# Vision transformer block: patch embedding, layer norm, attention, quantised feed-forward

A Trainium2 kernel in raw Bass, and a series of changes to it. Each change is traced through the code, then its result is given.

A setup Block loads and folds the weights. The token Block then walks 14 grid rows: sync loads pixels into two slots of `x_t`, scalar and tensor reorder, transpose and embed each patch, vector adds the bias and takes `bn_stats`, and gpsimd derives the layer-norm factors and stores rows to `h_dram` and `xn_dram`. The last row is normalised and stored at the start of the attention Block. That Block runs a software pipeline over 128 images in which each step handles neighbouring images `d`, `a`, `b`, `c`, `e` at different stages, sharing eight PSUM banks. Each engine has its own program, and within a Block counted semaphores order every hand-over between engines and every reuse of a slot or bank.

## The inputs

The reference program's inputs, by name, type and shape:

~~~text
x: float32 [128, 224, 224, 3]
cls_tok: float32 [1, 1, 192]
L0_tok_W: float32 [3840, 192]
L0_tok_b: float32 [192]
L0_attn_Wq: float32 [192, 192]
L0_attn_Wk: float32 [192, 192]
L0_attn_Wv: float32 [192, 192]
L0_attn_Wo: float32 [192, 192]
L0_attn_anchor_w: float32 [6, 32, 6]
L0_attn_anchors: float32 [6, 6]
L0_attn_lam: float32 [6]
L0_ffn_weight_t: int8 [192, 192]
L0_ffn_bias: float32 [192]
~~~

## The kernel

This version passes the check below. Parts that the changes do not touch are left out, as marked.

~~~python
from contextlib import ExitStack
import concourse.bass as bass
from concourse import mybir
F32 = mybir.dt.float32
F32R = mybir.dt.float32r
BF16 = mybir.dt.bfloat16
I8 = mybir.dt.int8
ALU = mybir.AluOpType
ACT = mybir.ActivationFunctionType
AX_X = mybir.AxisListType.X
B, IMG, CH = 128, 224, 3
PT = 16
G = IMG // PT
HR = PT // 2
D = 192
H, HD = 6, 32
HG = H // 2
NTOK = G * G + 1
TP = NTOK + 1
TC = TP // 2
DC = D // 2
DA = 128
DB = D - DA
BIAS_LO = 96
NF = HR * PT
OW = HG * (HD + 1)
EA = 6
LN_EPS = 1e-5
SCALE = HD ** -0.5
ACT_INV = 50.0
EFF = 0.02 * 0.01
MAGIC = 12582912.0
GROUPS = 5
INTERIOR, LEFT, RIGHT = range(3)
Q, K, V, O = range(4)
class At:
    def __init__(self, k, r, mod):
        self.k, self.r, self.mod = k, r, mod
    def plus(self, j):
        return At(self.k, self.r + j, self.mod)
    @property
    def fixed(self):
        return isinstance(self.k, int)
    @property
# ... lines 45 to 51 left out
    def reuses(self, slots):
        return not self.fixed or self.n >= slots
    def count(self, per, more):
        return self.k * (self.mod * per) + (self.r * per + more)
# ... lines 56 to 59 left out
def vit_block(nc, x, cls_tok, tok_w, tok_b, wq, wk, wv, wo, anchor_w, anchors, lam, ffn_w, ffn_b, out):
    h_dram = nc.dram_tensor("h_scratch", (B, TP, D), F32).ap()
    xn_dram = nc.dram_tensor("xn_scratch", (B, TP, D), F32).ap()
    x_rows = x.rearrange("b (t r) w c -> t b (r w c)", r=PT)
    with ExitStack() as ctx:
        def sb(name, shape, dt=F32, where=ctx):
            return where.enter_context(nc.sbuf_tensor(name, shape, dt))
        def sem(name):
            return ctx.enter_context(nc.semaphore(name))
        banks = [ctx.enter_context(nc.psum_tensor(f"bank{i}", [128, 512], F32)) for i in range(8)]
# ... lines 70 to 85 left out
        with ExitStack() as attention:
            build_attention(nc, locals())
def norm_factors(nc, link, st, v, half):
    link(nc.gpsimd.tensor_tensor(v[0], st[:, :, 1], st[:, :, 4], ALU.add))
    link(nc.gpsimd.tensor_tensor(v[1], st[:, :, 1], st[:, :, 4], ALU.subtract))
    link(nc.gpsimd.tensor_tensor(v[2], st[:, :, 2], st[:, :, 5], ALU.add))
    link(nc.gpsimd.tensor_tensor(v[3], v[1], v[1], ALU.mult))
    link(nc.gpsimd.tensor_scalar(v[4], v[2], 1.0 / D, LN_EPS, ALU.mult, ALU.add))
    link(nc.gpsimd.tensor_scalar(v[5], v[3], 0.25, 0.0, ALU.mult, ALU.add))
    link(nc.gpsimd.tensor_tensor(v[4], v[4], v[5], ALU.add))
    link(nc.gpsimd.tensor_tensor(v[6], v[4], half, ALU.pow))
    link(nc.gpsimd.tensor_scalar(v[7], v[0], -0.5, 0.0, ALU.mult, ALU.add))
def build_tokens(nc, s):
    (ctx, tokens, sb, sem, banks, ident, wa_hi, wa_lo, wb, wb_key, wo_hi, wo_lo, ffn_w_bf, ffn_bias, minus_half,
     h_dram, xn_dram, x_rows) = (
        s[n] for n in ("ctx", "tokens", "sb", "sem", "banks", "ident", "wa_hi", "wa_lo", "wb", "wb_key", "wo_hi",
                       "wo_lo", "ffn_w_bf", "ffn_bias", "minus_half", "h_dram", "xn_dram", "x_rows"))
    h_t, xn_t, stats, ln = (s[n] for n in ("h_t", "xn_t", "stats", "ln"))
    e_t = sb("e_t", [NF, 2, 2, 3, CH, 2, D], F32R, tokens)
    x_t = sb("x_t", [B, 2, PT * IMG * CH], F32, tokens)
    tok_bias = sb("tok_bias", [B, D], F32, tokens)
    x_landed = [sem(f"x_landed{i}") for i in range(2)]
    w_landed = sem("w_landed")
    small_landed = sem("small_landed")
    biases_landed = sem("biases_landed")
    cls_landed = sem("cls_landed")
    pads_stored = sem("pads_stored")
    zeroed = sem("zeroed")
    zeros_made = sem("zeros_made")
    ident_made = sem("ident_made")
    masks_made = sem("masks_made")
    crops_summed = sem("crops_summed")
# ... lines 118 to 127 left out
    with ExitStack() as setup:
# ... lines 129 to 143 left out
        SETS = ((0, 0), (0, 1), (1, 0))
        EDGE = (1, 1)
        bias = slice(DB, DB + 1)
        def parts(rh, part, col):
            return (e_t[:, rh, part, col, :, i, :] for i in range(2))
        def colours(ap):
            return ap.rearrange("p (c d) -> p c d", c=CH)
# ... lines 151 to 154 left out
        def weight(i, chunk, dst, p0, p1):
            src = banks[i][p0:p1, chunk * D:(chunk + 1) * D]
            dst = dst[p0:p1, i, :]
            return (src, dst) if i == V else (by_group(src), grouped(dst))
        with nc.Block() as block:
            @block.sync
            def _(sp):
                def load(dst, src, landed=small_landed):
                    sp.dma_start(dst, src).then_inc(landed, 16)
                sp.dma_start(raw[:, :, :, :].rearrange("p a g n -> p a (g n)"),
                             s["tok_w"].rearrange("(a p g) d -> p a (g d)", a=2, p=NF)).then_inc(w_landed, 16)
                for i, w in enumerate(("wq", "wk", "wv", "wo")):
                    by_half = s[w].rearrange("(a p) n -> p a n", p=DC)
                    load(w_raw[:, i, :, 0:D], by_half)
                    if i != O:
                        load(w_raw[:, i, :, D:DA + 2 * DB], by_half[:, :, DA:D])
                load(aw_row[bias], s["anchor_w"].rearrange("h d e -> (h d e)").rearrange("(o n) -> o n", o=1))
                load(an_row[bias], s["anchors"].rearrange("h e -> (h e)").rearrange("(o n) -> o n", o=1))
                load(lam_row[bias], s["lam"].rearrange("(o n) -> o n", o=1))
                load(ffn_raw[:].bitcast(mybir.dt.int32), s["ffn_w"].rearrange("(a p) n -> p a n", p=DC))
                sp.dma_start(x_t[:, 0, :], x_rows[0]).then_inc(x_landed[0], 16)
                load(tok_bias[:], s["tok_b"].rearrange("(o n) -> o n", o=1).broadcast_to([B, D]), biases_landed)
                load(ffn_bias[:], s["ffn_b"].rearrange("(o n) -> o n", o=1).broadcast_to([TC, D]), biases_landed)
                sp.wait_ge(biases_landed, 32)
            @block.gpsimd
            def _(pool):
                pool.memset(ident[:], 0.0).then_inc(zeroed, 1)
                pool.wait_ge(zeroed, 1)
                pool.affine_select(out=ident[:], in_=ident[:], compare_op=ALU.not_equal, fill=1.0, base=0,
                                   pattern=[[-1, 128]], channel_multiplier=1).then_inc(ident_made, 1)
                pool.memset(minus_half[:], -0.5).then_inc(ident_made, 1)
                rh, part = EDGE
                w = [raw[:, rh, g, :] for g in range(GROUPS)]
                pool.wait_ge(w_landed, 16)
                pool.wait_ge(masks_made, 2)
                nc.gpsimd.tensor_tensor(edge_sum[:, 0, :], w[0], w[2], ALU.add).then_inc(edge_made, 1)
                nc.gpsimd.tensor_tensor(edge_sum[:, 1, :], w[0], w[4], ALU.add).then_inc(edge_made, 1)
                nc.gpsimd.tensor_scalar(edge_sum[:, 2, :], w[4], m_left[:, 0:1], None, ALU.mult).then_inc(edge_made, 1)
                nc.gpsimd.tensor_scalar(edge_sum[:, 3, :], w[2], m_right[:, 0:1], None, ALU.mult).then_inc(edge_made, 1)
                pool.wait_ge(edge_made, 4)
                for col, (a, b) in ((INTERIOR, (edge_sum[:, 0, :], w[4])),
                                    (LEFT, (edge_sum[:, 0, :], edge_sum[:, 2, :])),
                                    (RIGHT, (edge_sum[:, 1, :], edge_sum[:, 3, :]))):
                    nc.gpsimd.tensor_tensor(edge[:, col, :], a, b, ALU.add).then_inc(edge_full, 1)
                pool.wait_ge(small_landed, 16 * (7 + 4))
                pool.wait_ge(edge_full, 3)
                nc.gpsimd.tensor_tensor(aw_row[bias], aw_row[bias],
                                        an_row[bias].unsqueeze(2).broadcast_to([1, H, HD, EA]), ALU.mult)\
                    .then_inc(bias_step, 1)
                pool.wait_ge(bias_step, 1)
                for col in range(3):
                    hi, lo = parts(rh, part, col)
                    pool.wait_ge(edge_high, col + 1)
                    nc.gpsimd.tensor_tensor(lo, colours(edge[:, col, :]), hi.bitcast(F32), ALU.subtract)\
                        .then_inc(edge_made, 1)
            @block.tensor
            def _(pe):
                pe.wait_ge(ident_made, 2)
                pe.wait_ge(small_landed, 16 * (7 + 4))
                for i in range(4):
                    for ic in range(2):
                        for oc in range(2):
                            rows = slice(ic * DA, (ic + 1) * DA) if i != O else slice(ic * DC, (ic + 1) * DC)
                            last = pe.transpose(banks[i][0:DA if i != O else DC, ic * D + oc * DC:ic * D + (oc + 1) * DC],
                                                w_raw[:, i, oc, rows], ident[0:DC, 0:DC])
                last.then_inc(w_turned, 1)
# ... lines 221 to 243 left out
                high_parts(2)
            @block.vector
            def _(dve):
                dve.wait_ge(ident_made, 2)
                diag = ident[:, :].rearrange("p (a b) -> p a b", b=PT)
                for mask, cols in ((m_right, slice(0, HR)), (m_left, slice(HR, PT))):
                    nc.vector.tensor_reduce(out=mask[:], in_=diag[:, :, cols], axis=mybir.AxisListType.XY,
                                            op=ALU.add).then_inc(masks_made, 1)
                dve.wait_ge(masks_made, 2)
                dve.wait_ge(w_landed, 16)
                def complete(n, summed):
                    def add(j, a, b):
                        nc.vector.tensor_tensor(total[j], a, b, ALU.add).then_inc(crops_summed, 1)
                    rh, part = SETS[n]
                    w = [raw[:, rh, g, :] for g in range(GROUPS)]
                    total = [sums[:, j, :] for j in range(4)]
                    left_kept, right_kept = w[1], w[3]
                    if n:
                        dve.wait_ge(full_made, 3 * n)
                    if not part:
                        add(0, w[1], w[2])
                        add(1, w[3], w[4])
                        summed += 2
                        dve.wait_ge(crops_summed, summed)
                        left_kept, right_kept = total[0], total[1]
                    add(2, w[0], left_kept)
                    add(3, w[0], right_kept)
                    summed += 2
                    dve.wait_ge(crops_summed, summed)
                    out = [full[:, n % 2, col, :] for col in range(3)]
                    nc.vector.tensor_tensor(out[INTERIOR], total[2], right_kept, ALU.add).then_inc(full_made, 1)
                    nc.vector.scalar_tensor_tensor(out=out[LEFT], in0=right_kept, scalar=m_left[:, 0:1],
                                                   in1=total[2], op0=ALU.mult, op1=ALU.add).then_inc(full_made, 1)
                    nc.vector.scalar_tensor_tensor(out=out[RIGHT], in0=left_kept, scalar=m_right[:, 0:1],
                                                   in1=total[3], op0=ALU.mult, op1=ALU.add).then_inc(full_made, 1)
                    return summed
                def low_parts(n):
                    for col in range(3):
                        dve.wait_ge(high_copied, 3 * n + col + 1)
                        hi, lo = parts(*SETS[n], col)
                        nc.vector.tensor_tensor(lo, colours(full[:, n % 2, col, :]), hi.bitcast(F32),
                                                ALU.subtract).then_inc(prep, 1)
                def low(dst, src, hi, i):
                    if i == K:
# ... lines 288 to 307 left out
                dve.wait_ge(bias_step, 1)
                nc.vector.tensor_reduce(out=kb_row[bias], in_=aw_row[bias], axis=AX_X, op=ALU.add).then_inc(bias_step, 1)
                dve.wait_ge(bias_step, 2)
                nc.vector.tensor_tensor(kb_row[bias], kb_row[bias], lam_row[bias].unsqueeze(2).broadcast_to([1, H, HD]),
                                        ALU.mult).then_inc(bias_step, 1)
                low_parts(2)
                dve.wait_ge(bias_step, 3)
# ... lines 315 to 318 left out
                nc.vector.tensor_tensor(grouped(wb_key[BIAS_LO:BIAS_LO + 1, :]), key_bias,
                                        grouped(wb_key[bias, :]).bitcast(F32), ALU.subtract).then_inc(bias_step, 1)
    x_p = sb("x_p", [B, 2, 2, CH, NF], F32, tokens)
    xt_hi = sb("xt_hi", [NF, 2, 6, B], F32R, tokens)
# ... lines 323 to 337 left out
    def token_bank(p):
        return banks[4 + p]
    def rows(eng, step):
# ... lines 341 to 345 left out
        for t in range(G - 2, G):
            step(At(0, t, 2))
    def kept_rows(t, rh):
        return int(t.fixed and ((rh == 0 and t.n == 0) or (rh == 1 and t.n == G - 1)))
    LN_PER = 10
    with nc.Block() as block:
        @block.sync
        def _(sp):
            def step(t):
                if t.fixed and t.n == 0:
                    return
                if t.fixed and t.n == 1:
                    sp.wait_ge(cls_landed, 16)
                if t.reuses(2):
                    sp.wait_ge(reordered, t.count(G, -G))
                sp.dma_start(x_t[:, t.slot, :], x_rows[t.n]).then_inc(x_landed[t.slot], 16)
            rows(sp, step)
# ... lines 363 to 383 left out
            def step(t):
                for j in range(G):
                    p = j % 2
                    pe.wait_ge(reordered, t.count(G, j + 1))
                    if not (t.fixed and t.n == 0 and j < 2):
                        pe.wait_ge(lo_made, t.count(G, j - 1))
                    for c in range(6):
                        rh, ch = c // 3, c % 3
                        last = pe.transpose(turned_bank(p, rh)[:, ch * B:(ch + 1) * B],
                                            x_p[:, p, rh, ch, :], ident[:])
                    last.then_inc(turned, 1)
                    if j > 0:
                        embed(t, j - 1)
                    elif not (t.fixed and t.n == 0):
                        embed(t.plus(-1), G - 1)
                if t.fixed and t.n == G - 1:
                    embed(t, G - 1)
            rows(pe, step)
        @block.scalar
        def _(act):
# ... lines 404 to 413 left out
            def step(t):
                act.wait_ge(x_landed[t.slot], t.landed(16))
                pix = x_t[:, t.slot, :].rearrange("b (r g c k) -> b g k r c", r=PT, g=G, c=PT)
                for j in range(G):
                    p = j % 2
                    if not (t.fixed and t.n == 0 and j < 2):
                        act.wait_ge(turned, t.count(G, j - 1))
                    for rh in range(2):
                        last = nc.scalar.activation(x_p[:, p, rh, :, :].rearrange("b k (r c) -> b k r c", c=PT),
                                                    pix[:, j, :, rh * HR:(rh + 1) * HR, :], ACT.Copy)
                    last.then_inc(reordered, 1)
                    if j > 0:
                        high_part(t, j - 1)
                    elif not (t.fixed and t.n == 0):
                        high_part(t.plus(-1), G - 1)
                if t.fixed and t.n == G - 1:
                    high_part(t, G - 1)
            rows(act, step)
        @block.vector
        def _(dve):
            nc.vector.memset(h_t[:, 1, G, :], 0.0).then_inc(zeros_made, 1)
            def token_low(t, j):
                dve.wait_ge(embedded, t.count(G, j + 1))
                nc.vector.tensor_tensor(low_sum[:, j % 2, :], token_bank(j % 2)[:, D:2 * D], tok_bias[:],
                                        ALU.add).then_inc(low_made, 1)
            def token(t, j):
                if j == 0 and not (t.fixed and t.n < 2):
                    dve.wait_ge(h_stored[t.slot], t.before(16))
                    dve.wait_ge(ln_step, t.count(LN_PER, -LN_PER))
                dve.wait_ge(low_made, t.count(G, j + 1))
                nc.vector.tensor_tensor(h_t[:, t.slot, j, :], token_bank(j % 2)[:, 0:D], low_sum[:, j % 2, :],
                                        ALU.add).then_inc(h_made, 1)
            def measure(t, j):
                dve.wait_ge(h_made, t.count(G, j + 1))
                nc.vector.bn_stats(stats[:, t.slot, j, :], h_t[:, t.slot, j, :]).then_inc(stats_made, 1)
            def step(t):
                for j in range(G):
                    p = j % 2
                    if t.fixed and t.n == 0 and j == 2:
                        dve.wait_ge(cls_landed, 16)
                        nc.vector.bn_stats(stats[:, 0, G, :], h_t[:, 0, G, :])
                    dve.wait_ge(hi_made, t.count(G, j + 1))
                    if not (t.fixed and t.n == 0 and j < 2):
                        dve.wait_ge(embedded, t.count(G, j - 1))
                    for rh in range(2):
                        hi = xt_hi[:, p, 3 * rh:3 * rh + 3, :].bitcast(F32)
                        last = nc.vector.tensor_tensor(xt_lo[:, p, 3 * rh:3 * rh + 3, :],
                                                       turned_bank(p, rh)[:, 0:3 * B].rearrange("p (c b) -> p c b", b=B),
                                                       hi, ALU.subtract)
                    last.then_inc(lo_made, 1)
                    if j > 0:
                        token_low(t, j - 1)
                        if j > 1:
                            measure(t, j - 2)
                        token(t, j - 1)
                    elif not (t.fixed and t.n == 0):
                        token_low(t.plus(-1), G - 1)
                        measure(t.plus(-1), G - 2)
                        token(t.plus(-1), G - 1)
                        measure(t.plus(-1), G - 1)
                if t.fixed and t.n == G - 1:
                    token_low(t, G - 1)
                    measure(t, G - 2)
                    token(t, G - 1)
                    measure(t, G - 1)
            rows(dve, step)
        @block.gpsimd
        def _(pool):
            pool.dma_start(h_t[:, 0, G, :], s["cls_tok"][0, 0:1, :].broadcast_to([B, D])).then_inc(cls_landed, 16)
            pool.wait_ge(zeros_made, 1)
            pool.dma_start(h_dram[:, NTOK, :], h_t[:, 1, G, :]).then_inc(pads_stored, 16)
            pool.dma_start(xn_dram[:, NTOK, :], h_t[:, 1, G, :]).then_inc(pads_stored, 16)
            def step(t):
                if t.fixed and t.n == G - 1:
                    return
                first = t.fixed and t.n == 0
                T = G + 1 if first else G
                p = t.slot
                pool.wait_ge(stats_made, t.count(G, G))
                st = stats[:, p, 0:T, :]
                v = [ln[:, p, i, 0:T] for i in range(8)]
                at = [0]
                def link(ins):
                    at[0] += 1
                    ins.then_inc(ln_step, 1)
                    pool.wait_ge(ln_step, t.count(LN_PER, at[0]))
                    pool.sem_inc(passed, 1)
                norm_factors(nc, link, st, v, minus_half[:, 0:T])
                if not first:
                    pool.wait_ge(xn_stored, t.count(16, 16))
                    pool.sem_inc(passed, 1)
                for j in range(T):
                    last = nc.gpsimd.tensor_scalar(xn_t[:, j, :], h_t[:, p, j, :], ln[:, p, 7, j:j + 1],
                                                   ln[:, p, 6, j:j + 1], ALU.add, ALU.mult)
                last.then_inc(ln_step, 1)
                pool.wait_ge(ln_step, t.count(LN_PER, LN_PER))
                pool.sem_inc(passed, 1)
                if first:
                    pool.dma_start(h_dram[:, 0, :], h_t[:, 0, G, :]).then_inc(cls_landed, 16)
                    pool.dma_start(xn_dram[:, 0, :], xn_t[:, G, :]).then_inc(xn_stored, 16)
                at_token = t.n * G + 1
                pool.dma_start(h_dram[:, bass.ds(at_token, G), :], h_t[:, p, 0:G, :]).then_inc(h_stored[p], 16)
                pool.dma_start(xn_dram[:, bass.ds(at_token, G), :], xn_t[:, 0:G, :]).then_inc(xn_stored, 16)
            rows(pool, step)
            pool.wait_ge(pads_stored, 32)
            pool.wait_ge(cls_landed, 32)
            for p in range(2):
                pool.wait_ge(h_stored[p], 16 * (G // 2 - p))
            pool.wait_ge(xn_stored, 16 * G)
def build_attention(nc, s):
    (ctx, attention, sb, sem, banks, ident, wa_hi, wa_lo, wb, wb_key, wo_hi, wo_lo, ffn_w_bf, ffn_bias, minus_half,
     h_dram, xn_dram, out) = (
        s[n] for n in ("ctx", "attention", "sb", "sem", "banks", "ident", "wa_hi", "wa_lo", "wb", "wb_key", "wo_hi",
                       "wo_lo", "ffn_w_bf", "ffn_bias", "minus_half", "h_dram", "xn_dram", "out"))
    h_t, xn_t, stats, ln = (s[n] for n in ("h_t", "xn_t", "stats", "ln"))
    NS = 3
    ST = 3 * HD
    def tile(name, shape, dt=F32):
# ... lines 532 to 559 left out
    S_BANK, T_BANK, O_BANK, MISC = banks[0:2], banks[2:4], banks[4], banks[5:8]
    def wide(bank, parts):
        return bank[0:parts, 0:2 * TP].rearrange("p (a n) -> p a n", a=2)
# ... lines 563 to 585 left out
    LAST = (G - 1) % 2
# ... lines 587 to 596 left out
    with nc.Block() as block:
        @block.sync
        def _(sp):
# ... lines 600 to 608 left out
            def step(i):
                d, a, b, e, ahead = i.plus(2), i.plus(1), i, i.plus(-2), i.plus(3)
                if i.fixed and i.n == -2:
                    load_xn(d)
                if ahead.within(B):
                    load_xn(ahead)
                if b.within(B):
                    if b.reuses(NS):
                        sp.wait_ge(h1_done, b.count(1, 1 - NS))
                    sp.dma_start(h_in[:, b.slot, :, :], h_dram[b.n].rearrange("(c p) d -> p c d", p=TC))\
                        .then_inc(h_landed[b.slot], 16)
                if d.within(B):
                    if d.reuses(NS):
                        sp.wait_ge(st_done, d.count(H, H - H * NS))
                    sp.wait_ge(qhi_done, d.count(1, 1))
                    stack(d, q_st, 0, q_hi)
                    stack(d, q_st, 1, q_hi)
                    sp.wait_ge(qlo_done, d.count(1, 1))
                    stack(d, q_st, 2, q_lo)
                    sp.wait_ge(khi_done, d.count(1, 1))
                    stack(d, k_st, 0, k_hi)
                    stack(d, k_st, 2, k_hi)
                    sp.wait_ge(klo_done, d.count(1, 1))
                    stack(d, k_st, 1, k_lo)
                if a.within(B):
                    sp.wait_ge(mrow_done, a.count(1, 1))
                    sp.dma_start(q_st[ST:ST + 2, a.slot, :, :].bitcast(F32), max_rows[:, a.slot, :].bitcast(F32)).then_inc(max_landed[a.slot], 16)
                if e.within(B):
                    sp.wait_ge(y_done, e.count(1, 1))
                    sp.dma_start(out[e.n, 0:TC, :], y[:, e.slot, 0, :]).then_inc(y_stored[e.slot], 16)
                    sp.dma_start(out[e.n, TC:NTOK, :], y[0:NTOK - TC, e.slot, 1, :]).then_inc(y_stored[e.slot], 16)
            sp.dma_start(h_dram[:, (G - 1) * G + 1:NTOK, :], h_t[:, LAST, 0:G, :]).then_inc(last_row_stored, 16)
            sp.wait_ge(last_row_xn, G)
            sp.dma_start(xn_dram[:, (G - 1) * G + 1:NTOK, :], xn_t[:, 0:G, :]).then_inc(last_row_stored, 16)
# ... lines 643 to 647 left out
        def _(pe):
# ... lines 649 to 654 left out
            def products(n, w, out_cols, tokens):
# ... lines 656 to 658 left out
                return ((wa_hi[:, w, out_cols], xa_hi), (wa_lo[:, w, out_cols], xa_hi),
                        (wa_hi[:, w, out_cols], xa_lo), (wb[:, w, out_cols], x_hi[:, n.slot, 1, tokens]),
                        (rest, x_lo[0:kk, n.slot, 1, tokens]))
            def project_wide(bank, n, w):
                for g in range(2):
                    pairs = products(n, w, slice(g * DC, (g + 1) * DC), slice(0, TP))
                    for i, (weights, inputs) in enumerate(pairs):
                        last = pe.matmul(bank[0:DC, g * TP:(g + 1) * TP], weights, inputs, start=i == 0,
                                         stop=i == len(pairs) - 1)
                return last
# ... lines 669 to 695 left out
            def score_t(n, h):
                if h == 0:
                    pe.wait_ge(max_landed[n.slot], n.landed(16))
                if n.reuses(1) or h >= 2:
                    pe.wait_ge(exp_done, n.count(H, h - 1))
                for c in range(2):
                    last = pe.matmul(T_BANK[h % 2][0:TC, c * TP:(c + 1) * TP],
                                     k_st[:, n.slot, h, c * TC:(c + 1) * TC], q_st[:, n.slot, h, :],
                                     start=True, stop=True)
                last.then_inc(st_done, 1)
            def attend(n, h):
                pe.wait_ge(exp_done, n.count(H, h + 1))
                if h == 0:
                    pe.wait_ge(v_done, n.count(1, 1))
                    if n.reuses(1):
                        pe.wait_ge(norm_done, n.count(1, 0))
                g, j = h // HG, h % HG
                for kc in range(2):
                    kk = TC if kc == 0 else NTOK - TC
                    last = pe.matmul(O_BANK[0:OW, g * TP:(g + 1) * TP],
                                     vals[0:kk, n.slot, kc, g, j * OW:(j + 1) * OW],
                                     probs[0:kk, h % NS, kc, :],
                                     start=j == 0 and kc == 0, stop=j == HG - 1 and kc == 1)
                last.then_inc(av_done, 1)
# ... lines 720 to 726 left out
            def step(i):
                d, a, b, c, e = (i.plus(j) for j in (2, 1, 0, -1, -2))
                has_d, has_a, has_b, has_c, has_e = (n.within(B) for n in (d, a, b, c, e))
                if has_d:
                    pe.wait_ge(xn_landed[d.slot], d.landed(32))
                    if d.reuses(1):
                        pe.wait_ge(khi_done, d.count(1, 0))
                        pe.wait_ge(klo_done, d.count(1, 0))
                    turn(MISC[0], xn_in, d, DA).then_inc(xt_done, 1)
                if has_a:
                    score(a, 0)
# ... lines 738 to 742 left out
                if has_a:
                    if e.plus(-1).within(B):
                        pe.wait_ge(y_done, e.count(1, 0))
                    project_values(MISC[1], a).then_inc(vp_done, 1)
                    score(a, 2)
                if has_b:
                    score_t(b, 1)
                if has_c:
                    pe.wait_ge(norm_done, c.count(1, 1))
                    if has_b:
                        pe.wait_ge(mrow_done, b.count(1, 1))
                    turn(MISC[2], att, c, DC).then_inc(at_done, 1)
                if has_a:
                    score(a, 3)
                if has_b:
                    attend(b, 0)
                if has_a:
                    score(a, 4)
                if has_d:
                    pe.wait_ge(xhi_done, d.count(1, 1))
                    pe.wait_ge(xlo_done, d.count(1, 1))
                    project_wide(MISC[0], d, Q).then_inc(qp_done, 1)
                if has_e:
                    pe.wait_ge(quant_done, e.count(2, 2))
                    if has_a:
                        pe.wait_ge(v_done, a.count(1, 1))
                    turn(MISC[1], qx, e, DC).then_inc(qt_done, 1)
                if has_b:
                    score_t(b, 2)
                if has_a:
                    score(a, 5)
                if has_b:
                    attend(b, 1)
                    score_t(b, 3)
                if has_e:
                    pe.wait_ge(qxt_done, e.count(1, 1))
                    for cc in range(2):
                        for ic in range(2):
                            last = pe.matmul(MISC[1][0:TC, cc * D:(cc + 1) * D],
                                             qx_t[:, e.slot, ic, cc * TC:(cc + 1) * TC], ffn_w_bf[:, ic, :],
                                             start=ic == 0, stop=ic == 1)
                    last.then_inc(ff_done, 1)
                if has_d:
                    pe.wait_ge(qhi_done, d.count(1, 1))
                    pe.wait_ge(qlo_done, d.count(1, 1))
                    project_wide(MISC[0], d, K).then_inc(kp_done, 1)
                if has_c:
                    pe.wait_ge(ahi_done, c.count(1, 1))
                    pe.wait_ge(alo_done, c.count(1, 1))
                    project_output(MISC[2], c).then_inc(op_done, 1)
                if has_b:
                    score_t(b, 4)
                    attend(b, 2)
                    score_t(b, 5)
                if has_a:
                    pe.wait_ge(mpart_done, a.count(2, 2))
                    if has_c:
                        pe.wait_ge(h1_done, c.count(1, 1))
                    for cc in range(2):
                        last = pe.transpose(MISC[2][0:2 * H, cc * TC:(cc + 1) * TC],
                                            max_parts[:, a.slot, cc, :].bitcast(F32), ident[0:TC, 0:TC])
                    last.then_inc(mt_done, 1)
# ... lines 805 to 811 left out
        def _(act):
# ... lines 813 to 819 left out
            def step(i):
                d, a, b, c, e = (i.plus(j) for j in (2, 1, 0, -1, -2))
                has_d, has_a, has_b, has_c, has_e = (n.within(B) for n in (d, a, b, c, e))
                if has_c:
                    act.wait_ge(av_done, c.count(H, H))
                    if c.reuses(NS):
                        act.wait_ge(back_done, c.count(1, 1 - NS))
                    copy(o_t[:, c.slot, :, :], wide(O_BANK, OW), ot_done)
                if has_d:
                    act.wait_ge(xt_done, d.count(1, 1))
                    if d.reuses(NS):
                        act.wait_ge(vp_done, d.count(1, 1 - NS))
                    copy(x_hi[:, d.slot, :, :], wide(MISC[0], DA), xhi_done)
                if has_b:
                    exps(b, 0)
                if has_a:
                    act.wait_ge(vp_done, a.count(1, 1))
                    if a.reuses(NS):
                        act.wait_ge(av_done, a.count(H, H - H * NS))
                    for cc in range(2):
                        last = nc.scalar.activation(
                            vals[:, a.slot, cc, :, :].rearrange("p g (j w) -> p g j w", j=HG)[:, :, :, 0:HD],
                            MISC[1][0:TC, cc * D:(cc + 1) * D].rearrange("p (g j d) -> p g j d", g=2, j=HG), ACT.Copy)
                    last.then_inc(v_done, 1)
                if has_b:
                    exps(b, 1)
                if has_c:
                    act.wait_ge(at_done, c.count(1, 1))
                    if c.reuses(NS):
                        act.wait_ge(op_done, c.count(1, 1 - NS))
                    copy(a_hi[:, c.slot, :, :], wide(MISC[2], DC), ahi_done)
                if has_d:
                    act.wait_ge(qp_done, d.count(1, 1))
                    if d.reuses(NS):
                        act.wait_ge(stacked[d.slot], d.before(96))
                    copy(q_hi[:, d.slot, :, :], wide(MISC[0], DC), qhi_done)
                if has_e:
                    act.wait_ge(qt_done, e.count(1, 1))
                    if e.reuses(NS):
                        act.wait_ge(ff_done, e.count(1, 1 - NS))
                    copy(qx_t[:, e.slot, :, :], wide(MISC[1], DC), qxt_done, bias=-MAGIC)
                if has_b:
                    exps(b, 2)
                    exps(b, 3)
                if has_d:
                    act.wait_ge(kp_done, d.count(1, 1))
                    copy(k_hi[:, d.slot, :, :], wide(MISC[0], DC), khi_done)
                if has_b:
                    exps(b, 4)
                    exps(b, 5)
                if has_a:
                    act.wait_ge(mt_done, a.count(1, 1))
                    if a.reuses(NS):
                        act.wait_ge(max_landed[a.slot], a.before(16))
                    copy(max_rows[:, a.slot, :], MISC[2][0:2 * H, 0:TP], mrow_done)
            images(act, step)
        @block.vector
        def _(dve):
            def low_part(dst, bank, hi, done):
                nc.vector.tensor_tensor(dst, wide(bank, DC), hi.bitcast(F32), ALU.subtract).then_inc(done, 1)
            def maxima(n, h):
                dve.wait_ge(scored, n.count(H, h + 1))
                if h == 0 and n.reuses(NS):
                    dve.wait_ge(mpart_done, n.count(2, 2 - 2 * NS))
                nc.vector.tensor_reduce(out=neg_max[:, n.slot, :, h], in_=wide(S_BANK[h % 2], TC)[:, :, 0:NTOK],
                                        axis=AX_X, op=ALU.max, negate=True).then_inc(max_done, 1)
            def step(i):
                d, a, b, c, e = (i.plus(j) for j in (2, 1, 0, -1, -2))
                has_d, has_a, has_b, has_c, has_e = (n.within(B) for n in (d, a, b, c, e))
                if has_a:
                    maxima(a, 0)
                if has_c:
                    dve.wait_ge(back_done, c.count(1, 1))
# ... lines 893 to 895 left out
                    dve.wait_ge(sum_done, c.count(1, 1))
                    if c.reuses(NS):
                        dve.wait_ge(at_done, c.count(1, 1 - NS))
                    nc.vector.tensor_tensor(att[:, c.slot, :, :].rearrange("p c (g j d) -> p (c g) j d", g=2, j=HG),
                                            heads[:, :, 0:HG * HD].rearrange("p q (j d) -> p q j d", j=HG),
                                            inv.unsqueeze(3).broadcast_to([TC, 4, HG, HD]),
                                            ALU.mult).then_inc(norm_done, 1)
                if has_a:
                    maxima(a, 1)
                if has_d:
                    dve.wait_ge(xhi_done, d.count(1, 1))
                    if d.reuses(NS):
                        dve.wait_ge(vp_done, d.count(1, 1 - NS))
                    for ic, rows_in in enumerate((DA, DB)):
                        last = nc.vector.tensor_tensor(x_lo[0:rows_in, d.slot, ic, :], wide(MISC[0], rows_in)[:, ic, :],
                                                       x_hi[0:rows_in, d.slot, ic, :].bitcast(F32), ALU.subtract)
                    last.then_inc(xlo_done, 1)
                if has_a:
                    maxima(a, 2)
                if has_e:
                    dve.wait_ge(ln2_step, e.count(LN2_PER, LN2_PER))
                    nc.vector.tensor_scalar(qx[:, e.slot, :, :], qx[:, e.slot, :, :], ACT_INV, MAGIC, ALU.mult,
                                            ALU.add).then_inc(quant_done, 1)
                if has_a:
                    maxima(a, 3)
                if has_e:
                    dve.wait_ge(quant_done, e.count(2, 1))
                    nc.vector.tensor_scalar(qx[:, e.slot, :, :], qx[:, e.slot, :, :], MAGIC + 127.0, MAGIC - 128.0,
                                            ALU.min, ALU.max).then_inc(quant_done, 1)
                if has_c:
                    dve.wait_ge(ahi_done, c.count(1, 1))
                    if c.reuses(NS):
                        dve.wait_ge(op_done, c.count(1, 1 - NS))
                    low_part(a_lo[:, c.slot, :, :], MISC[2], a_hi[:, c.slot, :, :], alo_done)
                if has_a:
                    maxima(a, 4)
                if has_d:
                    dve.wait_ge(qhi_done, d.count(1, 1))
                    if d.reuses(NS):
                        dve.wait_ge(stacked[d.slot], d.before(96))
                    low_part(q_lo[:, d.slot, :, :], MISC[0], q_hi[:, d.slot, :, :], qlo_done)
                if has_a:
# ... lines 938 to 943 left out
                    nc.vector.tensor_tensor(max_parts[:, a.slot, :, H:2 * H], neg_max[:, a.slot, :, :],
                                            max_parts[:, a.slot, :, 0:H].bitcast(F32), ALU.subtract)                        .then_inc(mpart_done, 1)
                if has_e:
                    dve.wait_ge(ff_done, e.count(1, 1))
# ... lines 948 to 950 left out
                    nc.vector.scalar_tensor_tensor(out=y[:, e.slot, :, :], in0=rows(MISC[1]), scalar=EFF,
                                                   in1=hb[:, e.slot, :, :], op0=ALU.mult, op1=ALU.add)                        .then_inc(y_done, 1)
                if has_d:
                    dve.wait_ge(khi_done, d.count(1, 1))
                    low_part(k_lo[:, d.slot, :, :], MISC[0], k_hi[:, d.slot, :, :], klo_done)
                if has_c:
# ... lines 957 to 960 left out
                    nc.vector.tensor_tensor(h1[:, c.slot, :, :], rows(MISC[2]), h_in[:, c.slot, :, :],
                                            ALU.add).then_inc(h1_done, 1)
                    dve.wait_ge(h1_done, c.count(1, 1))
                    for cc in range(2):
# ... lines 965 to 972 left out
            for j in range(G):
                nc.vector.tensor_scalar(xn_t[:, j, :], h_t[:, LAST, j, :], ln[:, LAST, 7, j:j + 1],
                                        ln[:, LAST, 6, j:j + 1], ALU.add, ALU.mult).then_inc(last_row_xn, 1)
            nc.vector.memset(k_st[ST:ST + 2, :, :, :].bitcast(F32), 1.0).then_inc(consts, 1)
            nc.vector.memset(x_lo[DB:BIAS_LO + 1, :, 1, :].bitcast(F32), 1.0).then_inc(consts, 1)
            images(dve, step)
        @block.gpsimd
        def _(pool):
            def step(i):
                c = i.plus(-1)
                if not c.within(B):
                    return
                pool.wait_ge(st2_done, c.count(1, 1))
                st = st2[:, c.slot, :, :]
                v = [ln2[:, c.slot, j, :] for j in range(9)]
                at = [0]
                def link(ins):
                    at[0] += 1
                    ins.then_inc(ln2_step, 1)
                    pool.wait_ge(ln2_step, c.count(LN2_PER, at[0]))
                    pool.sem_inc(passed, 1)
                norm_factors(nc, link, st, v, minus_half[0:TC, 0:2])
                if c.reuses(NS):
                    pool.wait_ge(qt_done, c.count(1, 1 - NS))
                    pool.sem_inc(passed, 1)
                for cc in range(2):
                    nc.gpsimd.tensor_scalar(qx[:, c.slot, cc, :], h1[:, c.slot, cc, :], v[7][:, cc:cc + 1],
                                            v[6][:, cc:cc + 1], ALU.add, ALU.mult).then_inc(ln2_step, 1)
                if c.reuses(NS):
                    pool.wait_ge(y_done, c.count(1, 1 - NS))
                nc.gpsimd.tensor_tensor(hb[:, c.slot, :, :], h1[:, c.slot, :, :],
                                        ffn_bias[:].unsqueeze(1).broadcast_to([TC, 2, D]), ALU.add).then_inc(hb_done, 1)
            made = [0]
            def link_last(ins):
# ... lines 1007 to 1012 left out
_INS = ["x", "cls_tok", "L0_tok_W", "L0_tok_b", "L0_attn_Wq", "L0_attn_Wk", "L0_attn_Wv", "L0_attn_Wo",
        "L0_attn_anchor_w", "L0_attn_anchors", "L0_attn_lam", "L0_ffn_weight_t", "L0_ffn_bias"]
_OUTS = [((B, NTOK, D), "float32")]
def kernel(**inputs):
# ... lines 1017 to 1022 left out
    for name in _INS:
# ... lines 1024 to 1027 left out
        args.append(nc.dram_tensor(f"in_{name}_dram", a.shape, _mybir.dt.from_np(a.dtype), kind="ExternalInput").ap())
    for i, (shape, dtype) in enumerate(_OUTS):
        dt = _mybir.dt.from_np(_np.dtype(dtype))
        args.append(nc.dram_tensor(f"out_{i}_dram", shape, dt, kind="ExternalOutput").ap())
# ... lines 1032 to 1035 left out
~~~

## The check

Each version is built for the chip and then run in the instruction-level simulator with its race detector on. The run must end, and the outputs must be finite and agree with the reference within bounds. A version can fail by a data race (a PSUM bank conflict among them), a semaphore race, a deadlock, NaN or inf, wrong values, a read of memory that it has not written, or a refusal by the build. The simulator fills memory that was never written with NaN and refuses most reads of bytes that still belong to an earlier tile.

## Change 1, to the kernel above

~~~diff
--- before.py
+++ after.py
@@ -449,9 +449,6 @@
             def step(t):
                 for j in range(G):
                     p = j % 2
-                    if t.fixed and t.n == 0 and j == 2:
-                        dve.wait_ge(cls_landed, 16)
-                        nc.vector.bn_stats(stats[:, 0, G, :], h_t[:, 0, G, :])
                     dve.wait_ge(hi_made, t.count(G, j + 1))
                     if not (t.fixed and t.n == 0 and j < 2):
                         dve.wait_ge(embedded, t.count(G, j - 1))
@@ -484,8 +481,6 @@
             pool.dma_start(h_dram[:, NTOK, :], h_t[:, 1, G, :]).then_inc(pads_stored, 16)
             pool.dma_start(xn_dram[:, NTOK, :], h_t[:, 1, G, :]).then_inc(pads_stored, 16)
             def step(t):
-                if t.fixed and t.n == G - 1:
-                    return
                 first = t.fixed and t.n == 0
                 T = G + 1 if first else G
                 p = t.slot
@@ -774,6 +769,10 @@
                 if has_b:
                     attend(b, 1)
                     score_t(b, 3)
+                if has_d:
+                    pe.wait_ge(qhi_done, d.count(1, 1))
+                    pe.wait_ge(qlo_done, d.count(1, 1))
+                    project_wide(MISC[0], d, K).then_inc(kp_done, 1)
                 if has_e:
                     pe.wait_ge(qxt_done, e.count(1, 1))
                     for cc in range(2):
@@ -782,10 +781,6 @@
                                              qx_t[:, e.slot, ic, cc * TC:(cc + 1) * TC], ffn_w_bf[:, ic, :],
                                              start=ic == 0, stop=ic == 1)
                     last.then_inc(ff_done, 1)
-                if has_d:
-                    pe.wait_ge(qhi_done, d.count(1, 1))
-                    pe.wait_ge(qlo_done, d.count(1, 1))
-                    project_wide(MISC[0], d, K).then_inc(kp_done, 1)
                 if has_c:
                     pe.wait_ge(ahi_done, c.count(1, 1))
                     pe.wait_ge(alo_done, c.count(1, 1))
@@ -902,6 +897,7 @@
                                             ALU.mult).then_inc(norm_done, 1)
                 if has_a:
                     maxima(a, 1)
+                    maxima(a, 2)
                 if has_d:
                     dve.wait_ge(xhi_done, d.count(1, 1))
                     if d.reuses(NS):
@@ -910,8 +906,6 @@
                         last = nc.vector.tensor_tensor(x_lo[0:rows_in, d.slot, ic, :], wide(MISC[0], rows_in)[:, ic, :],
                                                        x_hi[0:rows_in, d.slot, ic, :].bitcast(F32), ALU.subtract)
                     last.then_inc(xlo_done, 1)
-                if has_a:
-                    maxima(a, 2)
                 if has_e:
                     dve.wait_ge(ln2_step, e.count(LN2_PER, LN2_PER))
                     nc.vector.tensor_scalar(qx[:, e.slot, :, :], qx[:, e.slot, :, :], ACT_INV, MAGIC, ALU.mult,
~~~

The change drops the class token's `bn_stats`, lets gpsimd's token step also run for the last row, issues the K `project_wide` before the FFN matmuls, and moves `maxima(a, 2)` ahead of the `x_lo` subtraction. Two things are to be checked: whether `stats[:, 0, G, :]` is written before `norm_factors` reads it, and whether the closing waits on `h_stored` and `xn_stored` cover the last row's stores.

`measure` writes `stats[:, t.slot, j, :]` for `j` from 0 to 13, so row 0 fills indices 0 to 13 of slot 0 and raises `stats_made` to 14. Index `G` is 14. The line that filled it, `nc.vector.bn_stats(stats[:, 0, G, :], h_t[:, 0, G, :])`, is deleted, and it carried no increment. In gpsimd's step for row 0 `first` is true, `T` is 15 and `st` is `stats[:, 0, 0:T, :]`. The wait `pool.wait_ge(stats_made, t.count(G, G))` asks for 14 and passes. The first operation of `norm_factors` then adds `st[:, :, 1]` and `st[:, :, 4]` over 15 entries, and the fifteenth was never written.

With row 13 stored by gpsimd too, `h_stored[1]` rises to 7 * 16 = 112 and `xn_stored` to 15 * 16 = 240, while the closing waits ask for 96 and 224. They fall one store short on each. Those waits stand behind the whole row loop, so the read in row 0 is met first. On a chip the class token would be normalised from leftover bytes.

Verdict: it reads memory that it has not written, or goes out of bounds.

Result: the version read memory that it had not written, or went out of bounds.

~~~text
RuntimeError: Attempt to read data for sbuf tensor stats (id: 18) accessed memory that's partially uninitialized
~~~

## Change 2, to the kernel above

~~~diff
--- before.py
+++ after.py
@@ -105,7 +105,7 @@
     x_t = sb("x_t", [B, 2, PT * IMG * CH], F32, tokens)
     tok_bias = sb("tok_bias", [B, D], F32, tokens)
     x_landed = [sem(f"x_landed{i}") for i in range(2)]
-    w_landed = sem("w_landed")
+    w_landed = [sem(f"w_landed{rh}") for rh in range(2)]
     small_landed = sem("small_landed")
     biases_landed = sem("biases_landed")
     cls_landed = sem("cls_landed")
@@ -161,8 +161,10 @@
             def _(sp):
                 def load(dst, src, landed=small_landed):
                     sp.dma_start(dst, src).then_inc(landed, 16)
-                sp.dma_start(raw[:, :, :, :].rearrange("p a g n -> p a (g n)"),
-                             s["tok_w"].rearrange("(a p g) d -> p a (g d)", a=2, p=NF)).then_inc(w_landed, 16)
+                for rh in range(2):
+                    sp.dma_start(raw[:, rh, :, :].rearrange("p g n -> p (g n)"),
+                                 s["tok_w"].rearrange("(a p g) d -> a p (g d)", a=2, p=NF)[rh])\
+                        .then_inc(w_landed[rh], 16)
                 for i, w in enumerate(("wq", "wk", "wv", "wo")):
                     by_half = s[w].rearrange("(a p) n -> p a n", p=DC)
                     load(w_raw[:, i, :, 0:D], by_half)
@@ -185,7 +187,7 @@
                 pool.memset(minus_half[:], -0.5).then_inc(ident_made, 1)
                 rh, part = EDGE
                 w = [raw[:, rh, g, :] for g in range(GROUPS)]
-                pool.wait_ge(w_landed, 16)
+                pool.wait_ge(w_landed[rh], 16)
                 pool.wait_ge(masks_made, 2)
                 nc.gpsimd.tensor_tensor(edge_sum[:, 0, :], w[0], w[2], ALU.add).then_inc(edge_made, 1)
                 nc.gpsimd.tensor_tensor(edge_sum[:, 1, :], w[0], w[4], ALU.add).then_inc(edge_made, 1)
@@ -250,11 +252,11 @@
                     nc.vector.tensor_reduce(out=mask[:], in_=diag[:, :, cols], axis=mybir.AxisListType.XY,
                                             op=ALU.add).then_inc(masks_made, 1)
                 dve.wait_ge(masks_made, 2)
-                dve.wait_ge(w_landed, 16)
                 def complete(n, summed):
                     def add(j, a, b):
                         nc.vector.tensor_tensor(total[j], a, b, ALU.add).then_inc(crops_summed, 1)
                     rh, part = SETS[n]
+                    dve.wait_ge(w_landed[rh], 16)
                     w = [raw[:, rh, g, :] for g in range(GROUPS)]
                     total = [sums[:, j, :] for j in range(4)]
                     left_kept, right_kept = w[1], w[3]
@@ -774,6 +776,10 @@
                 if has_b:
                     attend(b, 1)
                     score_t(b, 3)
+                if has_d:
+                    pe.wait_ge(qhi_done, d.count(1, 1))
+                    pe.wait_ge(qlo_done, d.count(1, 1))
+                    project_wide(MISC[0], d, K).then_inc(kp_done, 1)
                 if has_e:
                     pe.wait_ge(qxt_done, e.count(1, 1))
                     for cc in range(2):
@@ -782,10 +788,6 @@
                                              qx_t[:, e.slot, ic, cc * TC:(cc + 1) * TC], ffn_w_bf[:, ic, :],
                                              start=ic == 0, stop=ic == 1)
                     last.then_inc(ff_done, 1)
-                if has_d:
-                    pe.wait_ge(qhi_done, d.count(1, 1))
-                    pe.wait_ge(qlo_done, d.count(1, 1))
-                    project_wide(MISC[0], d, K).then_inc(kp_done, 1)
                 if has_c:
                     pe.wait_ge(ahi_done, c.count(1, 1))
                     pe.wait_ge(alo_done, c.count(1, 1))
@@ -902,6 +904,7 @@
                                             ALU.mult).then_inc(norm_done, 1)
                 if has_a:
                     maxima(a, 1)
+                    maxima(a, 2)
                 if has_d:
                     dve.wait_ge(xhi_done, d.count(1, 1))
                     if d.reuses(NS):
@@ -910,8 +913,6 @@
                         last = nc.vector.tensor_tensor(x_lo[0:rows_in, d.slot, ic, :], wide(MISC[0], rows_in)[:, ic, :],
                                                        x_hi[0:rows_in, d.slot, ic, :].bitcast(F32), ALU.subtract)
                     last.then_inc(xlo_done, 1)
-                if has_a:
-                    maxima(a, 2)
                 if has_e:
                     dve.wait_ge(ln2_step, e.count(LN2_PER, LN2_PER))
                     nc.vector.tensor_scalar(qx[:, e.slot, :, :], qx[:, e.slot, :, :], ACT_INV, MAGIC, ALU.mult,
~~~

The change splits the `tok_w` load into two DMAs with one `w_landed` semaphore per half, moves the vector wait into `complete`, and issues the K `project_wide` and `maxima(a, 2)` earlier. Two things are to be checked: whether every reader of `raw` waits for the half it reads, and whether the new tensor and vector orders leave no cycle among `scored`, `xlo_done`, `kp_done` and `ff_done`.

Each half of `raw` now has one DMA and its own semaphore, raised by 16. gpsimd unpacks `EDGE`, which is `(1, 1)`, so `pool.wait_ge(w_landed[rh], 16)` covers `raw[:, 1]`, the half its sums read. `complete` takes `rh` from `SETS[n]`, 0, 0 and 1, and waits on that half before its first add. Both DMAs move the same elements as the single one did. Each printed reader waits for its half.

On the tensor engine `score(a, 2)` precedes `pe.wait_ge(xlo_done, d.count(1, 1))`, so `maxima(a, 2)` can run ahead of the `x_lo` subtraction. The K product waits for `qhi_done` and `qlo_done`. Scalar makes `q_hi` before `qx_t`, and vector makes `q_lo` before its wait on `ff_done`, so neither needs the FFN matmuls. Those need `qxt_done`, which follows `qt_done`, issued before the K product. `khi_done` needs `exps(b, 3)`, whose `score_t(b, 3)` also stands earlier. K writes `MISC[0]` after both Q readers; the FFN writes `MISC[1]`. No circle closes.

Verdict: it passes the check.

Result: the version passed the check.

## Change 3, to the kernel above

~~~diff
--- before.py
+++ after.py
@@ -484,8 +484,6 @@
             pool.dma_start(h_dram[:, NTOK, :], h_t[:, 1, G, :]).then_inc(pads_stored, 16)
             pool.dma_start(xn_dram[:, NTOK, :], h_t[:, 1, G, :]).then_inc(pads_stored, 16)
             def step(t):
-                if t.fixed and t.n == G - 1:
-                    return
                 first = t.fixed and t.n == 0
                 T = G + 1 if first else G
                 p = t.slot
@@ -498,7 +496,15 @@
                     ins.then_inc(ln_step, 1)
                     pool.wait_ge(ln_step, t.count(LN_PER, at[0]))
                     pool.sem_inc(passed, 1)
-                norm_factors(nc, link, st, v, minus_half[:, 0:T])
+                link(nc.gpsimd.tensor_tensor(v[0], st[:, :, 1], st[:, :, 4], ALU.add))
+                link(nc.gpsimd.tensor_tensor(v[1], st[:, :, 1], st[:, :, 4], ALU.subtract))
+                link(nc.gpsimd.tensor_tensor(v[2], st[:, :, 2], st[:, :, 5], ALU.add))
+                link(nc.gpsimd.tensor_tensor(v[3], v[1], v[1], ALU.mult))
+                link(nc.gpsimd.tensor_scalar(v[4], v[2], 1.0 / D, LN_EPS, ALU.mult, ALU.add))
+                link(nc.gpsimd.tensor_scalar(v[5], v[3], 0.25, 0.0, ALU.mult, ALU.add))
+                link(nc.gpsimd.tensor_tensor(v[4], v[4], v[5], ALU.add))
+                link(nc.gpsimd.tensor_tensor(v[6], v[4], minus_half[:, 0:T], ALU.pow))
+                link(nc.gpsimd.tensor_scalar(v[7], v[0], -0.5, 0.0, ALU.mult, ALU.add))
                 if not first:
                     pool.wait_ge(xn_stored, t.count(16, 16))
                     pool.sem_inc(passed, 1)
@@ -518,8 +524,8 @@
             pool.wait_ge(pads_stored, 32)
             pool.wait_ge(cls_landed, 32)
             for p in range(2):
-                pool.wait_ge(h_stored[p], 16 * (G // 2 - p))
-            pool.wait_ge(xn_stored, 16 * G)
+                pool.wait_ge(h_stored[p], 16 * G // 2)
+            pool.wait_ge(xn_stored, 16 * (G + 1))
 def build_attention(nc, s):
     (ctx, attention, sb, sem, banks, ident, wa_hi, wa_lo, wb, wb_key, wo_hi, wo_lo, ffn_w_bf, ffn_bias, minus_half,
      h_dram, xn_dram, out) = (
@@ -902,6 +908,7 @@
                                             ALU.mult).then_inc(norm_done, 1)
                 if has_a:
                     maxima(a, 1)
+                    maxima(a, 2)
                 if has_d:
                     dve.wait_ge(xhi_done, d.count(1, 1))
                     if d.reuses(NS):
@@ -910,8 +917,6 @@
                         last = nc.vector.tensor_tensor(x_lo[0:rows_in, d.slot, ic, :], wide(MISC[0], rows_in)[:, ic, :],
                                                        x_hi[0:rows_in, d.slot, ic, :].bitcast(F32), ALU.subtract)
                     last.then_inc(xlo_done, 1)
-                if has_a:
-                    maxima(a, 2)
                 if has_e:
                     dve.wait_ge(ln2_step, e.count(LN2_PER, LN2_PER))
                     nc.vector.tensor_scalar(qx[:, e.slot, :, :], qx[:, e.slot, :, :], ACT_INV, MAGIC, ALU.mult,
~~~

The change lets gpsimd's token step run for the last row too, writes `norm_factors` out inline, raises the closing `h_stored` and `xn_stored` waits, and moves `maxima(a, 2)` ahead of the `x_lo` subtraction. Two things are to be checked: whether the closing counts equal all increments made, and whether `score(a, 2)` can complete without `xlo_done`.

Slot 0 stores rows 0, 2, ..., 12 and slot 1 rows 1, 3, ..., 13, seven each, so each `h_stored[p]` ends at 112, which is `16 * G // 2`. Row 0 makes two stores on `xn_stored`, the other thirteen rows one each: 15 * 16 = 240, which is `16 * (G + 1)`. Row 13 waits for `stats_made` at 13 * 14 + 14 = 196, the total that `measure` produces. The nine inlined links plus the last `tensor_scalar` make ten `ln_step` increments, equal to `LN_PER`. The closing counts are the exact totals, so every store has landed before gpsimd leaves. The attention Block's second pass over row 13 then rewrites the same values.

On the tensor engine the wait `pe.wait_ge(xlo_done, d.count(1, 1))` stands before `project_wide(MISC[0], d, Q)`, behind `score(a, 2)`, `score(a, 3)` and `score(a, 4)`. `project_values(MISC[1], a)` uses image `a`, whose `xlo_done` was awaited one step earlier, when it was `d`. Hence head 2's scores need nothing from the subtraction now behind `maxima(a, 2)`. The maxima keep the order 0 to 5, so each `max_done` count means the same head.

Verdict: it passes the check.

Result: the version passed the check.
